# A change to a kernel

A Trainium2 kernel in Tile for eight cores. Each change is traced through the code before it is run; then its result is given, and at the end why.

## The inputs

The reference program's inputs, by name, type and shape, before any split over the cores:

~~~text
x: bfloat16 [32, 512, 64]
adj: bfloat16 [512, 512]
L0_gnn_weight_self: bfloat16 [64, 64]
L0_gnn_weight_neighbor: bfloat16 [64, 64]
L0_gnn_bias: bfloat16 [64]
L1_gnn_net_params: bfloat16 [8192]
L2_gnn_W: bfloat16 [64, 64]
L2_gnn_a: bfloat16 [128]
L3_gnn_Wh: bfloat16 [8, 64, 128]
L3_gnn_bh: bfloat16 [8, 128]
L3_gnn_W_out: bfloat16 [1024, 64]
L3_gnn_b_out: bfloat16 [64]
~~~

## The kernel

This version passes the check below.

~~~python
from concourse import mybir, bass
from concourse.masks import make_identity
F32 = mybir.dt.float32
BF = mybir.dt.bfloat16
F16 = mybir.dt.float16
AF = mybir.ActivationFunctionType
ALU = mybir.AluOpType
AX = mybir.AxisListType
P = 128
T = 4
N = 512
F = 64
H = 8
D = 128
NB = 4
BIG2 = -9000000000000000.0
BIG3 = -1e16
def input_shard_spec():
    return {"x": (("core_a", "core_b", "hbm"), None, None)}
def kernel(tc, ins, outs):
    nc = tc.nc
    V, S, G, PE = nc.vector, nc.scalar, nc.gpsimd, nc.tensor
    out = outs[0]
    with (
        tc.sbuf_pool(name="const", bufs=1) as cp,
        tc.sbuf_pool(name="state", bufs=1) as sp,
        tc.sbuf_pool(name="work", bufs=2) as wp,
        tc.sbuf_pool(name="small", bufs=4) as mp,
        tc.psum_pool(name="ps_s", bufs=3) as ps_s,
        tc.psum_pool(name="ps_t", bufs=2) as ps_t,
        tc.psum_pool(name="ps_a", bufs=2) as ps_a,
        tc.psum_pool(name="ps_o", bufs=1) as ps_o,
    ):
        S.preload_act_table_set("natural_log_exp_and_others")
        adjn = cp.tile([P, T, N], BF, name="adjn")
        nc.sync.dma_start(out=adjn[:], in_=ins["adj"][:, :].rearrange("(p t) m -> p t m", t=T))
        xin = cp.tile([P, NB, T, F], BF, name="xin")
        nc.scalar.dma_start(out=xin[:], in_=ins["x"][:, :, :].rearrange("b (p t) f -> p b t f", t=T))
        Wn = cp.tile([P, F], BF, name="Wn")
        Ws = cp.tile([P, F], BF, name="Ws")
        W1 = cp.tile([P, 2, F], BF, name="W1")
        npv = ins["L1_gnn_net_params"][:].rearrange("(l f g) -> f l g", l=2, f=F)
        W2 = cp.tile([F, 2, F], BF, name="W2")
        WhP = cp.tile([P, H // 2, D], BF, name="WhP")
        wv = ins["L3_gnn_Wh"][:, :, :].rearrange("(i two) c d -> two c i d", two=2)
        for h in range(2):
            sl = slice(h * F, (h + 1) * F)
            nc.sync.dma_start(out=Wn[sl, :], in_=ins["L0_gnn_weight_neighbor"][:, :])
            nc.sync.dma_start(out=Ws[sl, :], in_=ins["L0_gnn_weight_self"][:, :])
            nc.sync.dma_start(out=W1[sl, :, :], in_=npv)
            nc.sync.dma_start(out=WhP[sl, :, :], in_=wv[h])
            nc.scalar.dma_start(out=W2[:, h, :], in_=ins["L2_gnn_W"][:, :])
        b0 = cp.tile([1, 2, F], BF, name="b0")
        b0v = ins["L0_gnn_bias"][:].rearrange("(o f) -> o f", o=1)
        for h in range(2):
            nc.scalar.dma_start(out=b0[:, h, :], in_=b0v)
        a2 = cp.tile([F, 2], BF, name="a2")
        with nc.allow_non_contiguous_dma("small"):
            nc.scalar.dma_start(out=a2[:], in_=ins["L2_gnn_a"][:].rearrange("(k f) -> f k", k=2))
        bhn = cp.tile([H, D], BF, name="bhn")
        nc.scalar.dma_start(out=bhn[:], in_=ins["L3_gnn_bh"][:, :])
        Wout = cp.tile([P, H, F], BF, name="Wout")
        nc.scalar.dma_start(out=Wout[:], in_=ins["L3_gnn_W_out"][:, :].rearrange("(h d) f -> d h f", h=H))
        bout = cp.tile([P, F], BF, name="bout")
        nc.scalar.dma_start(out=bout[:], in_=ins["L3_gnn_b_out"][:].rearrange("(o f) -> o f", o=1).to_broadcast([P, F]))
        idf = cp.tile([P, P], F32, name="idf")
        make_identity(nc, idf[:])
        idb = cp.tile([P, P], BF, name="idb")
        V.tensor_copy(idb[:], idf[:])
        idh = cp.tile([P, P], F16, name="idh")
        V.tensor_copy(idh[:], idf[:])
        nid = cp.tile([P, P], BF, name="nid")
        V.tensor_scalar(nid[:], idf[:], BIG3, None, ALU.mult)
        ones = cp.tile([1, P], BF, name="ones")
        V.memset(ones[:], 1.0)
        eps = cp.tile([P, 1], F32, name="eps")
        V.memset(eps[:], 1e-5)
        def blockdiag(name, src, cols=F):
            t = cp.tile([P, 2, cols], BF, name=name)
            G.memset(t[:], 0.0)
            G.tensor_copy(t[0:F, 0, :], src[0:F, :])
            G.tensor_copy(t[F:P, 1, :], src[F:P, :])
            return t
        bWn = blockdiag("bWn", Wn)
        bWs = blockdiag("bWs", Ws)
        bW1 = [blockdiag("bW1%d" % i, W1[:, i, :]) for i in range(2)]
        adjp = cp.tile([P, T, N], BF, name="adjp")
        for t in range(T):
            V.tensor_copy(adjp[:, t, :].rearrange("p (j q) -> p j q", j=T),
                          adjn[:, t, :].rearrange("p (q j) -> p j q", j=T))
        adjT = cp.tile([P, T, N], BF, name="adjT")
        for j in range(T):
            pt = ps_t.tile([P, 2 * N], BF, name="pt")
            for t in range(T):
                PE.transpose(pt[:, t * P:(t + 1) * P], adjp[:, t, j * P:(j + 1) * P], idb[:])
            if j % 2:
                V.tensor_copy(adjT[:, j, :], pt[:, 0:N])
            else:
                S.copy(adjT[:, j, :], pt[:, 0:N])
        mask3 = cp.tile([P, T, N], F16, name="mask3")
        V.tensor_scalar(mask3[:], adjp[:], 0.0, None, ALU.is_equal)
        mask3b = cp.tile([P, T, N], BF, name="mask3b")
        V.tensor_copy(mask3b[:], mask3[:])
        adjm = cp.tile([P, T, N], BF, name="adjm")
        V.tensor_tensor(adjm[:], adjp[:], mask3b[:], ALU.add)
        mb2 = cp.tile([P, T, N], BF, name="mb2")
        V.tensor_scalar(mb2[:], adjp[:], 0.0, BIG2, ALU.is_le, ALU.mult)
        W2T = cp.tile([P, 2, F], BF, name="W2T")
        G.memset(W2T[:], 0.0)
        pt = ps_t.tile([P, 2 * N], BF, name="pt")
        PE.transpose(pt[:, 0:F], W2[:].rearrange("o k f -> o (k f)"), idb[0:F, 0:F])
        V.tensor_copy(W2T[0:F, 0, :], pt[0:F, 0:F])
        V.tensor_copy(W2T[F:P, 1, :], pt[F:P, 0:F])
        pa = ps_a.tile([P, N], F32, name="pa")
        PE.matmul(pa[:, 0:2], W2[:].rearrange("o k f -> o (k f)"), a2[:], start=True, stop=True)
        wa1 = cp.tile([P, 2], F16, name="wa1")
        V.memset(wa1[:], 0.0)
        V.tensor_copy(wa1[0:F, 0:1], pa[0:F, 0:1])
        V.tensor_copy(wa1[F:P, 1:2], pa[F:P, 0:1])
        wa2c = cp.tile([P, 1], F32, name="wa2c")
        V.tensor_copy(wa2c[:], pa[:, 1:2])
        wa2 = cp.tile([P, P], F16, name="wa2")
        V.tensor_copy(wa2[:], wa2c[:].to_broadcast([P, P]))
        bhT = cp.tile([P, H], F32, name="bhT")
        pt = ps_t.tile([P, 2 * N], BF, name="pt")
        PE.transpose(pt[:, 0:H], bhn[:], idb[0:H, 0:H])
        V.tensor_scalar(bhT[:], pt[:, 0:H], 0.99, None, ALU.mult)
        bhb = cp.tile([P, H], BF, name="bhb")
        V.tensor_copy(bhb[:], pt[:, 0:H])
        crow = cp.tile([1, F], BF, name="crow")
        pa = ps_a.tile([P, N], F32, name="pa")
        for h in range(H):
            PE.matmul(pa[0:1, 0:F], bhb[:, h:h + 1], Wout[:, h, :], start=(h == 0), stop=(h == H - 1))
        V.tensor_scalar(crow[:], pa[0:1, 0:F], 0.01, None, ALU.mult)
        M = cp.tile([P, H // 2, F], BF, name="M")
        A = cp.tile([F, H // 2, P], BF, name="A")
        for i in range(H // 2):
            pt = ps_t.tile([P, 2 * N], BF, name="pt")
            PE.transpose(pt[:, 0:P], WhP[:, i, :], idb[:])
            wt = wp.tile([P, P], BF, name="wt")
            V.tensor_copy(wt[:], pt[:, 0:P])
            pa = ps_a.tile([P, N], F32, name="pa")
            for h in range(2):
                sl = slice(h * F, (h + 1) * F)
                PE.matmul(pa[0:F, sl], wt[:, sl], wt[:, sl], start=True, stop=True)
            V.tensor_copy(A[:, i, :], pa[0:F, 0:P])
            pa = ps_a.tile([P, N], F32, name="pa")
            for h in range(2):
                sl = slice(h * F, (h + 1) * F)
                PE.matmul(pa[sl, 0:F], wt[:, sl], Wout[:, 2 * i + h, :], start=True, stop=True)
            V.tensor_scalar(M[:, i, :], pa[:, 0:F], 0.01, None, ALU.mult)
        rhs = [[cp.tile([P, 8, N], F16, name="rhs%d%d" % (k, e)) for e in range(2)] for k in range(2)]
        Z = [[cp.tile([P, N], BF, name="z%d%d" % (k, e)) for e in range(2)] for k in range(2)]
        for k in range(2):
            for e in range(2):
                dst = slice(F, P) if e == 0 else slice(0, F)
                rv = rhs[k][e][dst, :, :].rearrange("p (t o) n -> p t o n", o=2)
                for o in range(2):
                    nc.sync.dma_start(out=rv[:, :, o, :], in_=mask3[o * F:(o + 1) * F, :, :])
                lo = F if e == 0 else 0
                V.tensor_copy(Z[k][e][dst, :].rearrange("p (k n) -> p k n", n=F),
                              nid[dst, lo:lo + F].unsqueeze(1).to_broadcast([F, 8, F]))
        def layernorm(xv, hv, nb):
            g = nb * T
            s = mp.tile([P, g], F32, name="ln_s")
            V.tensor_reduce(s[:].rearrange("p (b t) -> p b t", t=T), xv, axis=AX.X, op=ALU.add)
            nm = mp.tile([P, g], F32, name="ln_m")
            V.tensor_scalar(nm[:], s[:], -1.0 / F, None, ALU.mult)
            c = wp.tile([P, g, F], F32, name="ln_c")
            cv = c[:].rearrange("p (b t) f -> p b t f", t=T)
            V.tensor_tensor(cv, xv, nm[:].rearrange("p (b t) -> p b t", t=T).unsqueeze(3).to_broadcast([P, nb, T, F]), ALU.add)
            sq = wp.tile([P, g, F], F32, name="ln_q")
            S.activation(sq[:], c[:], AF.Square)
            v = mp.tile([P, g], F32, name="ln_v")
            V.tensor_reduce(v[:], sq[:], axis=AX.X, op=ALU.add)
            lv = mp.tile([P, g], F32, name="ln_l")
            S.activation(lv[:], v[:], AF.Ln, bias=eps[:], scale=1.0 / F)
            r = mp.tile([P, g], F32, name="ln_r")
            S.activation(r[:], lv[:], AF.Exp, scale=-0.5)
            for b in range(nb):
                V.scalar_tensor_tensor(hv[:, b], c[:, b * T:(b + 1) * T, :], 0.0,
                                       r[:, b * T:(b + 1) * T].unsqueeze(2).to_broadcast([P, T, F]), ALU.max, ALU.mult)
        def transpose_pair(src, dst, idn, dt):
            pt = ps_t.tile([P, 2 * N], dt, name="pt")
            for t in range(T):
                PE.transpose(pt[:, t * P:(t + 1) * P], src[:, t, :], idn[:])
            V.tensor_copy(dst[:], pt[:, 0:N])
        def attend(p, rv):
            pts = wp.tile([P, T, T, P], F16, name="pts", bufs=2)
            for u in range(2):
                pt = ps_t.tile([P, 2 * N], F16, name="pt")
                for t in range(2):
                    for j in range(T):
                        PE.transpose(pt[:, (t * T + j) * P:(t * T + j + 1) * P], p[:, 2 * u + t, j * P:(j + 1) * P], idh[:])
                dv = pts[:, 2 * u:2 * u + 2, :, :].rearrange("p t j n -> p (t j n)")
                if u:
                    S.copy(dv, pt[:])
                else:
                    V.tensor_copy(dv, pt[:])
            po = ps_o.tile([P, T, F + 1], F32, name="po")
            for t in range(T):
                for j in range(T):
                    PE.matmul(po[:, t, :], pts[:, t, j, :], rv[:, j, :], start=(j == 0), stop=(j == T - 1))
            return po
        def normalise(po, dst):
            r = mp.tile([P, T], F32, name="rec")
            V.reciprocal(r[:], po[:, :, F])
            V.tensor_tensor(dst, po[:, :, 0:F], r[:].unsqueeze(2).to_broadcast([P, T, F]), ALU.mult)
        def adj_mul(h):
            pa = ps_a.tile([P, N], F32, name="pa")
            for j in range(T):
                PE.matmul(pa[:], h[:, j, :], adjT[:, j, :], start=(j == 0), stop=(j == T - 1))
            return pa
        def prologue(k):
            xv = xin[:, 2 * k:2 * k + 2]
            h = wp.tile([P, T, 2, F], F16, name="h")
            layernorm(xv, h[:].rearrange("p t b f -> p b t f"), 2)
            h2d = h[:].rearrange("p t b f -> p t (b f)")
            hT = wp.tile([P, N], F16, name="hT")
            transpose_pair(h2d, hT, idh, F16)
            pa = adj_mul(h2d)
            ts = wp.tile([P, N], F16, name="ts")
            S.copy(ts[:], pa[:])
            po = ps_a.tile([P, T, 2, F], F32, name="pa")
            for t in range(T):
                o = po[:, t].rearrange("p b f -> p (b f)")
                PE.matmul(o, hT[:, t * P:(t + 1) * P], bWs[:].rearrange("p b f -> p (b f)"), start=True, stop=False)
                PE.matmul(o, ts[:, t * P:(t + 1) * P], bWn[:].rearrange("p b f -> p (b f)"), start=False, stop=False)
                PE.matmul(o, ones[:], b0[:].rearrange("p b f -> p (b f)"), start=False, stop=True)
            x1 = sp.tile([P, 2, T, F], F32, name="x1_%d" % k)
            V.tensor_tensor(x1[:], xv, po[:].rearrange("p t b f -> p b t f"), ALU.add)
            h = wp.tile([P, T, 2, F], F16, name="h")
            layernorm(x1[:], h[:].rearrange("p t b f -> p b t f"), 2)
            pa = adj_mul(h[:].rearrange("p t b f -> p t (b f)"))
            ts = wp.tile([P, N], F16, name="ts")
            S.copy(ts[:], pa[:])
            po = ps_a.tile([P, T, 2, F], F32, name="pa")
            for t in range(T):
                PE.matmul(po[:, t].rearrange("p b f -> p (b f)"), ts[:, t * P:(t + 1) * P],
                          bW1[0][:].rearrange("p b f -> p (b f)"), start=True, stop=True)
            z = wp.tile([P, T, P], BF, name="z")
            S.activation(z[:], po[:].rearrange("p t b f -> p t (b f)"), AF.Relu)
            pa = adj_mul(z)
            tz = wp.tile([P, N], BF, name="tz")
            S.copy(tz[:], pa[:])
            po = ps_a.tile([P, T, 2, F], F32, name="pa")
            for t in range(T):
                PE.matmul(po[:, t].rearrange("p b f -> p (b f)"), tz[:, t * P:(t + 1) * P],
                          bW1[1][:].rearrange("p b f -> p (b f)"), start=True, stop=True)
            x2 = sp.tile([P, 2, T, F], F32, name="x2_%d" % k)
            for b in range(2):
                V.scalar_tensor_tensor(x2[:, b], po[:, :, b, :], 0.0, x1[:, b], ALU.max, ALU.add)
            h = wp.tile([P, T, 2, F], F16, name="h")
            layernorm(x2[:], h[:].rearrange("p t b f -> p b t f"), 2)
            hT = wp.tile([P, N], F16, name="hT")
            transpose_pair(h[:].rearrange("p t b f -> p t (b f)"), hT, idh, F16)
            po = ps_a.tile([P, T, 2, F], F32, name="pa")
            for t in range(T):
                PE.matmul(po[:, t].rearrange("p b f -> p (b f)"), hT[:, t * P:(t + 1) * P],
                          W2T[:].rearrange("p b f -> p (b f)"), start=True, stop=True)
            wh = wp.tile([P, 2, T, F + 1], F16, name="wh")
            G.memset(wh[:, :, :, F:F + 1], 1.0)
            S.copy(wh[:, :, :, 0:F].rearrange("p b t f -> p t b f"), po[:])
            pe1 = ps_a.tile([P, T, 2], F32, name="pa")
            for t in range(T):
                PE.matmul(pe1[:, t, :], hT[:, t * P:(t + 1) * P], wa1[:], start=True, stop=True)
            e1 = mp.tile([P, 2, T], F32, name="e1")
            V.tensor_copy(e1[:].rearrange("p b t -> p t b"), pe1[:])
            x3 = sp.tile([P, 2, T, F], F32, name="x3_%d" % k)
            for b in range(2):
                sl = slice(b * F, (b + 1) * F)
                pb = ps_a.tile([P, N], F32, name="pa")
                PE.matmul(pb[:], wa2[sl, :], hT[sl, :], start=True, stop=True)
                mx = mp.tile([P, T], F32, name="mx2")
                lg = [wp.tile([P, N], F32, name="sc", bufs=10) for t in range(T)]
                for t in range(T):
                    V.tensor_tensor_reduce(lg[t][:], pb[:], mb2[:, t, :], 1.0, -3.0e38, ALU.add, ALU.max, mx[:, t:t + 1])
                m1 = mp.tile([P, T], F32, name="m1")
                V.tensor_tensor(m1[:], mx[:], e1[:, b], ALU.add)
                m2 = mp.tile([P, T], F32, name="m2")
                V.scalar_tensor_tensor(m2[:], m1[:], 0.2, m1[:], ALU.mult, ALU.max)
                nm = mp.tile([P, T], F32, name="nm2")
                V.tensor_scalar(nm[:], m2[:], -1.0, None, ALU.mult)
                c1 = mp.tile([P, T], F32, name="c1")
                V.tensor_tensor(c1[:], e1[:, b], nm[:], ALU.add)
                c2 = mp.tile([P, T], F32, name="c2")
                V.scalar_tensor_tensor(c2[:], e1[:, b], 0.2, nm[:], ALU.mult, ALU.add)
                p = wp.tile([P, T, N], F16, name="p")
                pb2 = wp.tile([P, T, N], F16, name="p2", bufs=1)
                for t in range(T):
                    S.activation(p[:, t, :], lg[t][:], AF.Exp, bias=c1[:, t:t + 1])
                    S.activation(pb2[:, t, :], lg[t][:], AF.Exp, bias=c2[:, t:t + 1], scale=0.2)
                    V.tensor_tensor(p[:, t, :], p[:, t, :], pb2[:, t, :], ALU.max)
                o = attend(p, wh[:, b])
                hp = wp.tile([P, T, F], F32, name="hp")
                normalise(o, hp[:])
                mn = wp.tile([P, T, F], F32, name="mn")
                G.tensor_scalar(mn[:], hp[:], 0.0, None, ALU.min)
                S.activation(mn[:], mn[:], AF.Exp)
                V.scalar_tensor_tensor(x3[:, b], hp[:], 0.0, x2[:, b], ALU.max, ALU.add)
                V.scalar_tensor_tensor(x3[:, b], mn[:], -1.0, x3[:, b], ALU.add, ALU.add)
            return x3
        def softmax_rows(ps_tiles, p):
            mx = mp.tile([P, T], F32, name="mx")
            sc = [wp.tile([P, N], F32, name="sc", bufs=10) for t in range(T)]
            for t in range(T):
                V.tensor_tensor_reduce(sc[t][:], ps_tiles(t)[:], adjm[:, t, :], 1.0, -3.0e38, ALU.mult, ALU.max, mx[:, t:t + 1])
            nm = mp.tile([P, T], F32, name="nm")
            G.tensor_scalar(nm[:], mx[:], -1.0, None, ALU.mult)
            for t in range(T):
                S.activation(p[:, t, :], sc[t][:], AF.Exp, bias=nm[:, t:t + 1])
        def layer3(bi, x3):
            k = bi % 2
            h = wp.tile([P, T, F + 1], F16, name="h3")
            G.memset(h[:, :, F:F + 1], 1.0)
            layernorm(x3.unsqueeze(1), h[:, :, 0:F].unsqueeze(1), 1)
            hh = wp.tile([P, T, 2, F], F16, name="hh")
            G.tensor_copy(hh[:], h[:, :, 0:F].unsqueeze(2).to_broadcast([P, T, 2, F]))
            hT = wp.tile([P, N], F16, name="hT3")
            transpose_pair(hh[:].rearrange("p t b f -> p t (b f)"), hT, idh, F16)
            R = rhs[k]
            for e in range(2):
                sl = slice(e * F, (e + 1) * F)
                nc.sync.dma_start(out=R[e][sl, :, :], in_=hT[sl, :].unsqueeze(1).to_broadcast([F, 8, N]))
            cat = wp.tile([P, H, N], BF, name="cat")
            oTs = [wp.tile([P, N], F16, name="oT", bufs=8) for i in range(H // 2)]
            for i in range(H // 2):
                zz = Z[i % 2]
                pa = ps_a.tile([P, N], F32, name="pa")
                PE.matmul(pa[:], A[:, i, :], hT[0:F, :], start=True, stop=True)
                S.copy(zz[0][0:F, :], pa[0:F, :])
                V.tensor_copy(zz[1][F:P, :], pa[F:P, :])
                on = wp.tile([P, T, 2, F], F16, name="on")
                for e in range(2):
                    def scores(t, e=e):
                        pq = ps_s.tile([P, N], F32, name="pq")
                        for o in range(2):
                            blk = 2 * t + o
                            PE.matmul(pq[o * F:(o + 1) * F, :], zz[e][:, blk * F:(blk + 1) * F], R[e][:, blk, :], start=True, stop=True)
                        return pq
                    p = wp.tile([P, T, N], F16, name="p")
                    softmax_rows(scores, p)
                    po = attend(p, h)
                    normalise(po, on[:, :, e, :])
                oT = oTs[i]
                transpose_pair(on[:].rearrange("p t b f -> p t (b f)"), oT, idh, F16)
                for e in range(2):
                    sl = slice(e * F, (e + 1) * F)
                    pa = ps_a.tile([P, N], F32, name="pa")
                    PE.matmul(pa[:], WhP[sl, i, :], oT[sl, :], start=True, stop=True)
                    hd = 2 * i + e
                    S.activation(cat[:, hd, :], pa[:], AF.Relu, bias=bhT[:, hd:hd + 1], scale=0.99)
            ph = ps_a.tile([P, T, F], F32, name="pa")
            for t in range(T):
                tl = slice(t * P, (t + 1) * P)
                PE.matmul(ph[:, t, :], ones[:], crow[:], start=True, stop=False)
                for i in range(H // 2):
                    PE.matmul(ph[:, t, :], oTs[i][:, tl], M[:, i, :], start=False, stop=False)
                for hd in range(H):
                    PE.matmul(ph[:, t, :], cat[:, hd, tl], Wout[:, hd, :], start=False, stop=(hd == H - 1))
            hl = wp.tile([P, T, 3, F], BF, name="hl")
            V.tensor_copy(hl[:, :, 0, :], ph[:])
            V.tensor_tensor(hl[:, :, 1, :], ph[:], hl[:, :, 0, :], ALU.subtract)
            G.tensor_copy(hl[:, :, 2, :], hl[:, :, 0, :])
            hv = wp.tile([P, T, F + 1], BF, name="hv")
            G.memset(hv[:, :, F:F + 1], 1.0)
            G.tensor_copy(hv[:, :, 0:F], hl[:, :, 0, :])
            t1 = wp.tile([P, N], BF, name="t1")
            transpose_pair(hl[:, :, 0:2, :].rearrange("p t b f -> p t (b f)"), t1, idb, BF)
            t2 = wp.tile([P, N], BF, name="t2")
            transpose_pair(hl[:, :, 1:3, :].rearrange("p t b f -> p t (b f)"), t2, idb, BF)
            def scores2(t):
                pq = ps_s.tile([P, N], F32, name="pq")
                tl = slice(t * P, (t + 1) * P)
                PE.matmul(pq[:], nid[:], mask3b[:, t, :], start=True, stop=False)
                PE.matmul(pq[:], t1[0:F, tl], t1[0:F, :], start=False, stop=False)
                PE.matmul(pq[:], t1[:, tl], t2[:], start=False, stop=True)
                return pq
            p = wp.tile([P, T, N], F16, name="p")
            softmax_rows(scores2, p)
            po = attend(p, hv)
            y = wp.tile([P, T, F], F32, name="y")
            normalise(po, y[:])
            V.tensor_tensor(y[:], y[:], bout[:].unsqueeze(1).to_broadcast([P, T, F]), ALU.add)
            yl = wp.tile([P, T, F], F32, name="yl")
            V.scalar_tensor_tensor(yl[:], y[:], 0.01, y[:], ALU.mult, ALU.max)
            ob = wp.tile([P, T * F], BF, name="ob")
            V.tensor_tensor(ob[:].rearrange("p (t f) -> p t f", t=T), yl[:], x3, ALU.add)
            return ob
        ov = out[:, :, :].rearrange("(r b) (p t) f -> b p r (t f)", b=NB, t=T)
        for k in range(2):
            x3 = prologue(k)
            for b in range(2):
                ob = layer3(2 * k + b, x3[:, b])
                ev = wp.tile([P, 8, T * F], BF, name="ev")
                with tc.collective(replica_groups=[list(range(8))], shared_outs=[ev[:]], sems=1) as cc:
                    (recv,) = cc.sems
                    inc = cc.remote_dma_broadcast_einops(ev[:], ob[:], remote_sem=recv, repeat="R p f -> S p R f")
                    cc.wait_inc(recv, 16, acquire=[ev[:]])
                nc.sync.dma_start(out=ov[2 * k + b], in_=ev[:])
~~~

## The check

Each version is built for the chip and then run in the instruction-level simulator with its race detector on. The run must end, and the outputs must be finite and agree with the reference within bounds. A version can fail by a data race, a semaphore race, a deadlock, NaN or inf, wrong values, a read of memory that it has not written, or a refusal by the build. The simulator fills memory that was never written with NaN and refuses most reads of bytes that still belong to an earlier tile. Tile gives a tile its slot at its first write; tiles of one tag take their slots in the order in which the code first writes them, while other ready work may be reordered; a deadlock over slots is found when the kernel is built.

## Change 1, to the kernel above

~~~diff
--- before.py
+++ after.py
@@ -26,13 +26,12 @@
         tc.sbuf_pool(name="state", bufs=1) as sp,
         tc.sbuf_pool(name="work", bufs=2) as wp,
         tc.sbuf_pool(name="small", bufs=4) as mp,
-        tc.psum_pool(name="ps_s", bufs=3) as ps_s,
-        tc.psum_pool(name="ps_t", bufs=2) as ps_t,
+        tc.psum_pool(name="ps_s", bufs=5) as ps_s,
         tc.psum_pool(name="ps_a", bufs=2) as ps_a,
         tc.psum_pool(name="ps_o", bufs=1) as ps_o,
     ):
         S.preload_act_table_set("natural_log_exp_and_others")
-        adjn = cp.tile([P, T, N], BF, name="adjn")
+        adjn = wp.tile([P, T, N], BF, name="pts", bufs=3)
         nc.sync.dma_start(out=adjn[:], in_=ins["adj"][:, :].rearrange("(p t) m -> p t m", t=T))
         xin = cp.tile([P, NB, T, F], BF, name="xin")
         nc.scalar.dma_start(out=xin[:], in_=ins["x"][:, :, :].rearrange("b (p t) f -> p b t f", t=T))
@@ -90,14 +89,14 @@
                           adjn[:, t, :].rearrange("p (q j) -> p j q", j=T))
         adjT = cp.tile([P, T, N], BF, name="adjT")
         for j in range(T):
-            pt = ps_t.tile([P, 2 * N], BF, name="pt")
+            pt = ps_a.tile([P, 2 * N], BF, name="pa")
             for t in range(T):
                 PE.transpose(pt[:, t * P:(t + 1) * P], adjp[:, t, j * P:(j + 1) * P], idb[:])
             if j % 2:
                 V.tensor_copy(adjT[:, j, :], pt[:, 0:N])
             else:
                 S.copy(adjT[:, j, :], pt[:, 0:N])
-        mask3 = cp.tile([P, T, N], F16, name="mask3")
+        mask3 = wp.tile([P, T, N], F16, name="p", bufs=3)
         V.tensor_scalar(mask3[:], adjp[:], 0.0, None, ALU.is_equal)
         mask3b = cp.tile([P, T, N], BF, name="mask3b")
         V.tensor_copy(mask3b[:], mask3[:])
@@ -107,7 +106,7 @@
         V.tensor_scalar(mb2[:], adjp[:], 0.0, BIG2, ALU.is_le, ALU.mult)
         W2T = cp.tile([P, 2, F], BF, name="W2T")
         G.memset(W2T[:], 0.0)
-        pt = ps_t.tile([P, 2 * N], BF, name="pt")
+        pt = ps_a.tile([P, 2 * N], BF, name="pa")
         PE.transpose(pt[:, 0:F], W2[:].rearrange("o k f -> o (k f)"), idb[0:F, 0:F])
         V.tensor_copy(W2T[0:F, 0, :], pt[0:F, 0:F])
         V.tensor_copy(W2T[F:P, 1, :], pt[F:P, 0:F])
@@ -122,7 +121,7 @@
         wa2 = cp.tile([P, P], F16, name="wa2")
         V.tensor_copy(wa2[:], wa2c[:].to_broadcast([P, P]))
         bhT = cp.tile([P, H], F32, name="bhT")
-        pt = ps_t.tile([P, 2 * N], BF, name="pt")
+        pt = ps_a.tile([P, 2 * N], BF, name="pa")
         PE.transpose(pt[:, 0:H], bhn[:], idb[0:H, 0:H])
         V.tensor_scalar(bhT[:], pt[:, 0:H], 0.99, None, ALU.mult)
         bhb = cp.tile([P, H], BF, name="bhb")
@@ -135,7 +134,7 @@
         M = cp.tile([P, H // 2, F], BF, name="M")
         A = cp.tile([F, H // 2, P], BF, name="A")
         for i in range(H // 2):
-            pt = ps_t.tile([P, 2 * N], BF, name="pt")
+            pt = ps_a.tile([P, 2 * N], BF, name="pa")
             PE.transpose(pt[:, 0:P], WhP[:, i, :], idb[:])
             wt = wp.tile([P, P], BF, name="wt")
             V.tensor_copy(wt[:], pt[:, 0:P])
@@ -181,26 +180,31 @@
                 V.scalar_tensor_tensor(hv[:, b], c[:, b * T:(b + 1) * T, :], 0.0,
                                        r[:, b * T:(b + 1) * T].unsqueeze(2).to_broadcast([P, T, F]), ALU.max, ALU.mult)
         def transpose_pair(src, dst, idn, dt):
-            pt = ps_t.tile([P, 2 * N], dt, name="pt")
+            pt = ps_a.tile([P, 2 * N], dt, name="pa")
             for t in range(T):
                 PE.transpose(pt[:, t * P:(t + 1) * P], src[:, t, :], idn[:])
             V.tensor_copy(dst[:], pt[:, 0:N])
-        def attend(p, rv):
-            pts = wp.tile([P, T, T, P], F16, name="pts", bufs=2)
+        def transpose_p(p, dma):
+            pts = wp.tile([P, T * T, P], F16, name="pts", bufs=3)
+            if dma:
+                nc.sync.dma_start_transpose(out=pts[:], in_=p[:].rearrange("p t m -> p (t m)"))
+                return pts
             for u in range(2):
-                pt = ps_t.tile([P, 2 * N], F16, name="pt")
-                for t in range(2):
-                    for j in range(T):
-                        PE.transpose(pt[:, (t * T + j) * P:(t * T + j + 1) * P], p[:, 2 * u + t, j * P:(j + 1) * P], idh[:])
-                dv = pts[:, 2 * u:2 * u + 2, :, :].rearrange("p t j n -> p (t j n)")
+                pt = ps_s.tile([P, 2 * N], F16, name="pq")
+                for c in range(8):
+                    t, j = 2 * u + c // T, c % T
+                    PE.transpose(pt[:, c * P:(c + 1) * P], p[:, t, j * P:(j + 1) * P], idh[:])
+                dv = pts[:, 8 * u:8 * u + 8, :].rearrange("p c n -> p (c n)")
                 if u:
                     S.copy(dv, pt[:])
                 else:
                     V.tensor_copy(dv, pt[:])
+            return pts
+        def attend(pts, rv):
             po = ps_o.tile([P, T, F + 1], F32, name="po")
             for t in range(T):
                 for j in range(T):
-                    PE.matmul(po[:, t, :], pts[:, t, j, :], rv[:, j, :], start=(j == 0), stop=(j == T - 1))
+                    PE.matmul(po[:, t, :], pts[:, t * T + j, :], rv[:, j, :], start=(j == 0), stop=(j == T - 1))
             return po
         def normalise(po, dst):
             r = mp.tile([P, T], F32, name="rec")
@@ -267,89 +271,106 @@
             e1 = mp.tile([P, 2, T], F32, name="e1")
             V.tensor_copy(e1[:].rearrange("p b t -> p t b"), pe1[:])
             x3 = sp.tile([P, 2, T, F], F32, name="x3_%d" % k)
-            for b in range(2):
-                sl = slice(b * F, (b + 1) * F)
-                pb = ps_a.tile([P, N], F32, name="pa")
-                PE.matmul(pb[:], wa2[sl, :], hT[sl, :], start=True, stop=True)
-                mx = mp.tile([P, T], F32, name="mx2")
-                lg = [wp.tile([P, N], F32, name="sc", bufs=10) for t in range(T)]
-                for t in range(T):
-                    V.tensor_tensor_reduce(lg[t][:], pb[:], mb2[:, t, :], 1.0, -3.0e38, ALU.add, ALU.max, mx[:, t:t + 1])
-                m1 = mp.tile([P, T], F32, name="m1")
-                V.tensor_tensor(m1[:], mx[:], e1[:, b], ALU.add)
-                m2 = mp.tile([P, T], F32, name="m2")
-                V.scalar_tensor_tensor(m2[:], m1[:], 0.2, m1[:], ALU.mult, ALU.max)
-                nm = mp.tile([P, T], F32, name="nm2")
-                V.tensor_scalar(nm[:], m2[:], -1.0, None, ALU.mult)
-                c1 = mp.tile([P, T], F32, name="c1")
-                V.tensor_tensor(c1[:], e1[:, b], nm[:], ALU.add)
-                c2 = mp.tile([P, T], F32, name="c2")
-                V.scalar_tensor_tensor(c2[:], e1[:, b], 0.2, nm[:], ALU.mult, ALU.add)
-                p = wp.tile([P, T, N], F16, name="p")
-                pb2 = wp.tile([P, T, N], F16, name="p2", bufs=1)
-                for t in range(T):
-                    S.activation(p[:, t, :], lg[t][:], AF.Exp, bias=c1[:, t:t + 1])
-                    S.activation(pb2[:, t, :], lg[t][:], AF.Exp, bias=c2[:, t:t + 1], scale=0.2)
-                    V.tensor_tensor(p[:, t, :], p[:, t, :], pb2[:, t, :], ALU.max)
-                o = attend(p, wh[:, b])
-                hp = wp.tile([P, T, F], F32, name="hp")
-                normalise(o, hp[:])
-                mn = wp.tile([P, T, F], F32, name="mn")
-                G.tensor_scalar(mn[:], hp[:], 0.0, None, ALU.min)
-                S.activation(mn[:], mn[:], AF.Exp)
-                V.scalar_tensor_tensor(x3[:, b], hp[:], 0.0, x2[:, b], ALU.max, ALU.add)
-                V.scalar_tensor_tensor(x3[:, b], mn[:], -1.0, x3[:, b], ALU.add, ALU.add)
-            return x3
-        def softmax_rows(ps_tiles, p):
-            mx = mp.tile([P, T], F32, name="mx")
-            sc = [wp.tile([P, N], F32, name="sc", bufs=10) for t in range(T)]
-            for t in range(T):
-                V.tensor_tensor_reduce(sc[t][:], ps_tiles(t)[:], adjm[:, t, :], 1.0, -3.0e38, ALU.mult, ALU.max, mx[:, t:t + 1])
-            nm = mp.tile([P, T], F32, name="nm")
-            G.tensor_scalar(nm[:], mx[:], -1.0, None, ALU.mult)
-            for t in range(T):
-                S.activation(p[:, t, :], sc[t][:], AF.Exp, bias=nm[:, t:t + 1])
-        def layer3(bi, x3):
-            k = bi % 2
-            h = wp.tile([P, T, F + 1], F16, name="h3")
+            return x2, hT, wh, e1, x3
+        def l2_front(st, b, dma):
+            x2, hT, wh, e1, x3 = st
+            sl = slice(b * F, (b + 1) * F)
+            pb = ps_a.tile([P, N], F32, name="pa")
+            PE.matmul(pb[:], wa2[sl, :], hT[sl, :], start=True, stop=True)
+            mx = mp.tile([P, T], F32, name="mx2")
+            lg = [wp.tile([P, N], F32, name="lg", bufs=5) for t in range(T)]
+            for t in range(T):
+                V.tensor_tensor_reduce(lg[t][:], pb[:], mb2[:, t, :], 1.0, -3.0e38, ALU.add, ALU.max, mx[:, t:t + 1])
+            m1 = mp.tile([P, T], F32, name="m1")
+            V.tensor_tensor(m1[:], mx[:], e1[:, b], ALU.add)
+            m2 = mp.tile([P, T], F32, name="m2")
+            V.scalar_tensor_tensor(m2[:], m1[:], 0.2, m1[:], ALU.mult, ALU.max)
+            c1 = mp.tile([P, T], F32, name="c1")
+            V.tensor_tensor(c1[:], e1[:, b], m2[:], ALU.subtract)
+            c2 = mp.tile([P, T], F32, name="c2")
+            V.scalar_tensor_tensor(c2[:], e1[:, b], 0.2, m2[:], ALU.mult, ALU.subtract)
+            p = wp.tile([P, T, N], F16, name="p", bufs=3)
+            pb2 = wp.tile([P, T, N], F16, name="p2", bufs=1)
+            for t in range(T):
+                S.activation(p[:, t, :], lg[t][:], AF.Exp, bias=c1[:, t:t + 1])
+                S.activation(pb2[:, t, :], lg[t][:], AF.Exp, bias=c2[:, t:t + 1], scale=0.2)
+                V.tensor_tensor(p[:, t, :], p[:, t, :], pb2[:, t, :], ALU.max)
+            return transpose_p(p, dma)
+        def l2_back(st, b, pts):
+            x2, hT, wh, e1, x3 = st
+            o = attend(pts, wh[:, b])
+            hp = wp.tile([P, T, F], F32, name="hp")
+            normalise(o, hp[:])
+            mn = wp.tile([P, T, F], F32, name="mn")
+            G.tensor_scalar(mn[:], hp[:], 0.0, None, ALU.min)
+            S.activation(mn[:], mn[:], AF.Exp)
+            V.scalar_tensor_tensor(x3[:, b], hp[:], 0.0, x2[:, b], ALU.max, ALU.add)
+            V.scalar_tensor_tensor(x3[:, b], mn[:], -1.0, x3[:, b], ALU.add, ALU.add)
+        def softmax_rows(ps_tile, p):
+            for t in range(T):
+                pq = ps_tile(t)
+                mx = mp.tile([P, 1], F32, name="mx", bufs=8)
+                V.tensor_tensor_reduce(pq[:], pq[:], adjm[:, t, :], 1.0, -3.0e38, ALU.mult, ALU.max, mx[:])
+                nm = mp.tile([P, 1], F32, name="nm", bufs=8)
+                G.tensor_scalar(nm[:], mx[:], -1.0, None, ALU.mult)
+                S.activation(p[:, t, :], pq[:], AF.Exp, bias=nm[:])
+        class Batch:
+            pass
+        def l3_start(bi, x3):
+            B = Batch()
+            B.bi, B.x3 = bi, x3
+            h = wp.tile([P, T, F + 1], F16, name="h3", bufs=3)
             G.memset(h[:, :, F:F + 1], 1.0)
             layernorm(x3.unsqueeze(1), h[:, :, 0:F].unsqueeze(1), 1)
             hh = wp.tile([P, T, 2, F], F16, name="hh")
             G.tensor_copy(hh[:], h[:, :, 0:F].unsqueeze(2).to_broadcast([P, T, 2, F]))
             hT = wp.tile([P, N], F16, name="hT3")
             transpose_pair(hh[:].rearrange("p t b f -> p t (b f)"), hT, idh, F16)
-            R = rhs[k]
+            B.R = rhs[bi % 2]
             for e in range(2):
                 sl = slice(e * F, (e + 1) * F)
-                nc.sync.dma_start(out=R[e][sl, :, :], in_=hT[sl, :].unsqueeze(1).to_broadcast([F, 8, N]))
-            cat = wp.tile([P, H, N], BF, name="cat")
-            oTs = [wp.tile([P, N], F16, name="oT", bufs=8) for i in range(H // 2)]
-            for i in range(H // 2):
-                zz = Z[i % 2]
-                pa = ps_a.tile([P, N], F32, name="pa")
-                PE.matmul(pa[:], A[:, i, :], hT[0:F, :], start=True, stop=True)
-                S.copy(zz[0][0:F, :], pa[0:F, :])
-                V.tensor_copy(zz[1][F:P, :], pa[F:P, :])
-                on = wp.tile([P, T, 2, F], F16, name="on")
-                for e in range(2):
-                    def scores(t, e=e):
-                        pq = ps_s.tile([P, N], F32, name="pq")
-                        for o in range(2):
-                            blk = 2 * t + o
-                            PE.matmul(pq[o * F:(o + 1) * F, :], zz[e][:, blk * F:(blk + 1) * F], R[e][:, blk, :], start=True, stop=True)
-                        return pq
-                    p = wp.tile([P, T, N], F16, name="p")
-                    softmax_rows(scores, p)
-                    po = attend(p, h)
-                    normalise(po, on[:, :, e, :])
-                oT = oTs[i]
-                transpose_pair(on[:].rearrange("p t b f -> p t (b f)"), oT, idh, F16)
+                nc.sync.dma_start(out=B.R[e][sl, :, :], in_=hT[sl, :].unsqueeze(1).to_broadcast([F, 8, N]))
+            B.h, B.hT = h, hT
+            B.cat = wp.tile([P, H, N], BF, name="cat")
+            B.oT = [wp.tile([P, N], F16, name="oT", bufs=8) for i in range(H // 2)]
+            B.on = {}
+            return B
+        def l3_q(B, i):
+            zz = Z[i % 2]
+            pa = ps_a.tile([P, N], F32, name="pa")
+            PE.matmul(pa[:], A[:, i, :], B.hT[0:F, :], start=True, stop=True)
+            zs = wp.tile([P, N], BF, name="zs")
+            S.copy(zs[:], pa[:])
+            G.tensor_copy(zz[0][0:F, :], zs[0:F, :])
+            G.tensor_copy(zz[1][F:P, :], zs[F:P, :])
+        def head_front(B, hd, dma):
+            i, e = hd // 2, hd % 2
+            zz = Z[i % 2]
+            def scores(t):
+                pq = ps_s.tile([P, N], F32, name="pq")
+                for o in range(2):
+                    blk = 2 * t + o
+                    PE.matmul(pq[o * F:(o + 1) * F, :], zz[e][:, blk * F:(blk + 1) * F], B.R[e][:, blk, :], start=True, stop=True)
+                return pq
+            p = wp.tile([P, T, N], F16, name="p", bufs=3)
+            softmax_rows(scores, p)
+            return transpose_p(p, dma)
+        def head_back(B, hd, pts):
+            i, e = hd // 2, hd % 2
+            po = attend(pts, B.h)
+            if e == 0:
+                B.on[i] = wp.tile([P, T, 2, F], F16, name="on")
+            normalise(po, B.on[i][:, :, e, :])
+            if e == 1:
+                transpose_pair(B.on[i][:].rearrange("p t b f -> p t (b f)"), B.oT[i], idh, F16)
                 for e in range(2):
                     sl = slice(e * F, (e + 1) * F)
                     pa = ps_a.tile([P, N], F32, name="pa")
-                    PE.matmul(pa[:], WhP[sl, i, :], oT[sl, :], start=True, stop=True)
-                    hd = 2 * i + e
-                    S.activation(cat[:, hd, :], pa[:], AF.Relu, bias=bhT[:, hd:hd + 1], scale=0.99)
+                    PE.matmul(pa[:], WhP[sl, i, :], B.oT[i][sl, :], start=True, stop=True)
+                    h2 = 2 * i + e
+                    S.activation(B.cat[:, h2, :], pa[:], AF.Relu, bias=bhT[:, h2:h2 + 1], scale=0.99)
+        def out_front(B, dma):
+            cat, oTs = B.cat, B.oT
             ph = ps_a.tile([P, T, F], F32, name="pa")
             for t in range(T):
                 tl = slice(t * P, (t + 1) * P)
@@ -365,6 +386,7 @@
             hv = wp.tile([P, T, F + 1], BF, name="hv")
             G.memset(hv[:, :, F:F + 1], 1.0)
             G.tensor_copy(hv[:, :, 0:F], hl[:, :, 0, :])
+            B.hv = hv
             t1 = wp.tile([P, N], BF, name="t1")
             transpose_pair(hl[:, :, 0:2, :].rearrange("p t b f -> p t (b f)"), t1, idb, BF)
             t2 = wp.tile([P, N], BF, name="t2")
@@ -376,25 +398,67 @@
                 PE.matmul(pq[:], t1[0:F, tl], t1[0:F, :], start=False, stop=False)
                 PE.matmul(pq[:], t1[:, tl], t2[:], start=False, stop=True)
                 return pq
-            p = wp.tile([P, T, N], F16, name="p")
+            p = wp.tile([P, T, N], F16, name="p", bufs=3)
             softmax_rows(scores2, p)
-            po = attend(p, hv)
+            return transpose_p(p, dma)
+        def out_back(B, pts, ob):
+            po = attend(pts, B.hv)
             y = wp.tile([P, T, F], F32, name="y")
             normalise(po, y[:])
-            V.tensor_tensor(y[:], y[:], bout[:].unsqueeze(1).to_broadcast([P, T, F]), ALU.add)
+            G.tensor_tensor(y[:], y[:], bout[:].unsqueeze(1).to_broadcast([P, T, F]), ALU.add)
             yl = wp.tile([P, T, F], F32, name="yl")
             V.scalar_tensor_tensor(yl[:], y[:], 0.01, y[:], ALU.mult, ALU.max)
-            ob = wp.tile([P, T * F], BF, name="ob")
-            V.tensor_tensor(ob[:].rearrange("p (t f) -> p t f", t=T), yl[:], x3, ALU.add)
-            return ob
-        ov = out[:, :, :].rearrange("(r b) (p t) f -> b p r (t f)", b=NB, t=T)
-        for k in range(2):
-            x3 = prologue(k)
-            for b in range(2):
-                ob = layer3(2 * k + b, x3[:, b])
-                ev = wp.tile([P, 8, T * F], BF, name="ev")
-                with tc.collective(replica_groups=[list(range(8))], shared_outs=[ev[:]], sems=1) as cc:
-                    (recv,) = cc.sems
-                    inc = cc.remote_dma_broadcast_einops(ev[:], ob[:], remote_sem=recv, repeat="R p f -> S p R f")
-                    cc.wait_inc(recv, 16, acquire=[ev[:]])
-                nc.sync.dma_start(out=ov[2 * k + b], in_=ev[:])
+            V.tensor_tensor(ob.rearrange("p (t f) -> p t f", t=T), yl[:], B.x3, ALU.add)
+        obs = [sp.tile([P, NB - 1, T * F], BF, name="ob0"), sp.tile([P, 1, T * F], BF, name="ob1")]
+        ov = out[:, :, :].rearrange("(r b) (p t) f -> p r b (t f)", b=NB, t=T)
+        def exchange(ob, b0, nb):
+            ev = sp.tile([P, 8, nb * T * F], BF, name="ev%d" % b0)
+            with tc.collective(replica_groups=[list(range(8))], shared_outs=[ev[:]], sems=1) as cc:
+                (recv,) = cc.sems
+                cc.remote_dma_broadcast_einops(ev[:], ob[:].rearrange("p b f -> p (b f)"), remote_sem=recv, repeat="R p f -> S p R f")
+                cc.wait_inc(recv, 16, acquire=[ev[:]])
+            for b in range(nb):
+                nc.sync.dma_start(out=ov[:, :, b0 + b, :], in_=ev[:, :, b * T * F:(b + 1) * T * F])
+        pending = []
+        def step(front, back):
+            r = front()
+            while pending:
+                pending.pop(0)()
+            pending.append(lambda: back(r))
+        def flush():
+            while pending:
+                pending.pop(0)()
+        st = {0: prologue(0)}
+        Bs = {}
+        def l2_unit(b, dma):
+            s_ = st[b // 2]
+            step(lambda: l2_front(s_, b % 2, dma), lambda r: l2_back(s_, b % 2, r))
+        def out_unit(b, dma):
+            ob = obs[b // (NB - 1)][:, b % (NB - 1), :]
+            step(lambda: out_front(Bs[b], dma), lambda r: out_back(Bs[b], r, ob))
+        l2_unit(0, True)
+        l2_unit(1, True)
+        flush()
+        for b in range(NB):
+            dma = b < NB - 1
+            if b not in Bs:
+                Bs[b] = l3_start(b, st[b // 2][4][:, b % 2])
+                l3_q(Bs[b], 0)
+            for hd in range(H):
+                if hd % 2 == 0 and hd < H - 2:
+                    l3_q(Bs[b], hd // 2 + 1)
+                if hd == 6 and b < NB - 1:
+                    Bs[b + 1] = l3_start(b + 1, st[(b + 1) // 2][4][:, (b + 1) % 2])
+                    l3_q(Bs[b + 1], 0)
+                step(lambda: head_front(Bs[b], hd, dma), lambda r, B=Bs[b], hd=hd: head_back(B, hd, r))
+                if hd == 2 and b > 0:
+                    out_unit(b - 1, True)
+                if b == 0 and hd == 2:
+                    st[1] = prologue(1)
+                if b == 0 and hd in (4, 5):
+                    l2_unit(hd - 2, True)
+                if b == NB - 1 and hd == 4:
+                    exchange(obs[0], 0, NB - 1)
+        out_unit(NB - 1, False)
+        flush()
+        exchange(obs[1], NB - 1, 1)
~~~

### Trace

1. The hunks, in order.
 - Pools: `ps_t` is removed and `ps_s` goes from 3 to 5 buffers.
 - `adjn` moves to `wp` tag `pts`, and `mask3` to `wp` tag `p`, both with 3 buffers.
 - All former `pt` tiles move to `ps_a` tag `pa`.
 - `attend` is split: `transpose_p` fills `pts` by DMA transpose on SP, or by PE through tag `pq`.
 - Layer 2 becomes `l2_front`/`l2_back`; logits use tag `lg` (5), and `nm2` disappears.
 - `softmax_rows` works in place in PSUM; `mx` and `nm` are `[P, 1]` with 8 buffers.
 - `layer3` becomes `l3_start`, `l3_q`, `head_front`, `head_back`, `out_front` and `out_back`; `zs` is new, and `h3` has 3 buffers.
 - `obs` and `ev0`/`ev3` live in `sp`; four exchanges become two. A one-deep `pending` list drives the order.

2. PSUM: before, 3+2+2+1 = 8 banks; after, 5+2+1 = 8. A `[P, 2 * N]` 2-byte tile is 2048 bytes, one bank, as is `[P, N]` F32. Exactly full.

3. SBUF, with tiles rounded to 32 bytes. Before: `const` 75,968, `state` 12,288, `work` 119,488, `small` 1,920, total 209,664. Changes: `adjn` and `mask3` −8,192; third `pts` and `p` +8,192; `sc` −20,480; `lg` +10,240; `zs` +2,048; `h3` +544; `ev` 16,384 − 8,192; `ob` 2,048 − 1,024; `small` +128. Net +1,696, total 211,360. The Trainium skill gives about 208 KiB usable, so about 1.4 KiB remains.

4. Can two buffers of `pa` deadlock? In the `A`/`M` loop, `pt` is copied to `wt` before the first `pa`, which is copied to `A` before the second is written. In `out_front`, `ph` is last read by `V.tensor_tensor(hl[:, :, 1, :], ph[:], ...)`, before `transpose_pair` writes its tile. In `prologue`, each `pa` is evacuated before its consumer produces another. `pb` in `l2_front` is alone through four reductions. No point needs three live tiles.

5. `pq`: four score tiles per head, each freed by its own `S.activation(p[:, t, :], pq[:], ...)`. With `dma` false, two transpose tiles follow in the same tag and depend only on `p`. None waits for a later tile. Closed.

6. In-place reduction: `V.tensor_tensor_reduce(pq[:], pq[:], adjm[:, t, :], ...)`. Is this legal? There is one PSUM input and one SBUF input, and the output is 4-byte, as the skill's PSUM page requires of a VectorE write. Input and output coincide exactly in F32, which keeps one element per step. ScalarE reads `pq` after the write through Tile's dependency. The mask product and maximum are the same arithmetic as before. `nm` is made by GpSimd from SBUF `mx`, not from PSUM.

7. DMA transpose layout: the input is `p` as [128, 2048] F16 and the output `[P, 16, 128]`. Block c = t·4+j holds columns 128c to 128c+127, so `pts[q, c, n]` = p[n, 128c+q]. `attend` reads `pts[:, t * T + j, :]`; t=0,j=0 is c=0, t=2,j=1 is c=9, t=3,j=3 is c=15. The PE path agrees: u=1, c=7 gives t=3, j=3, stored at 15. The DMA page's conditions hold: 2-byte dtype, SBUF destination, 128 partitions, HWDGE issue, 32-byte alignment. All transposes come from SP, one stream.

8. Do the closures bind late? `step` runs `front()` immediately, so free `b`, `hd` and `dma` have current values. Head backs bind `B=Bs[b], hd=hd`; `l2_unit` and `out_unit` bind their own parameters. `r` is local to each `step` call. Correct results reach each back.

9. Order of producers. `l2_unit(0)`, `l2_unit(1)` and `flush()` fill both halves of `x3_0`. At b=0, hd=2, `st[1]` is set; layer-2 units 2 and 3 run after heads 4 and 5. The unit-3 back pops in head 6's step, before `Bs[2]` starts at b=1, hd=6. Note that `Bs[1]`, started at b=0, hd=6, reads only `x3_0`.

10. Z and R reuse. At hd=0, `l3_q(...,1)` writes `Z[1]`; at hd=2, `Z[0]`, whose readers, heads 0 and 1, are already emitted. At hd=6, batch b+1 writes `Z[0]` while heads 6 and 7 use `Z[1]`. `rhs[(b+1) % 2]` was last read by batch b−1. The new `zs` copies touch matching partitions, 0–63 and 64–127, leaving the `nid` halves intact.

11. Rotating tags held across batches. `cat` (2): batch b is read in `out_front` after head 2 of b+1; the `cat` of b+2 is first written in a back of b+2. `oT` (8) holds two batches of four. `h3` needs two of three. `hT3` of b is last read by `l3_q(...,3)` at hd=4, before b+1 starts. `pts` needs at most two of three; `adjn` and `mask3` end in setup, `mask3` after its eight DMAs. `hT` and `wh` of `st[0]` are finished before `prologue(1)`. No cycle appears.

12. Softmax constants: `c1` = e1−m2 and `c2` = 0.2·e1−m2, equal to the former sums with `nm`.

13. Exchange. `obs` indices: b=0,1,2 give `ob0[:, 0..2]`, b=3 gives `ob1[:, 0]`. `out_unit(2)` is issued after head 2 of b=3; its back pops in head 3's step, so `ob0` is full before hd=4. Each `ev0` row is 768 elements; the output takes slices of 256 into `ov[:, :, b, :]`, matching `p r (t f)`. `wait_inc(recv, 16, ...)` is per collective and each has its own `ev`, so no buffer is rewritten while being read.

14. Can transposes overlap remote writes? The hang page warns of that pairing. In b=3, `dma` is false and `out_unit(3, False)` uses PE; the last DMA transpose, of `out_unit(2, True)`, is read by the back that completes `ob0`, so a core's own send follows all its transposes. Whether a ready signal can leave early, letting a peer's write arrive during a transpose, rests on the collective's builder, whose lines are left out. A peer's broadcast still needs that peer's readiness from everyone.

15. Weighing: no certain fault is found. The riskiest new access is the SP transpose into `pts`; its block order is closed by `pts[:, t * T + j, :]`, and its separation from the exchange by `dma = b < NB - 1` for the heads and, for `out_unit(2, True)`, by the back that completes `ob0`. Thin SBUF slack and the unseen ready signal leave some doubt. The forecast is a pass.

Verdict before the run: it passes the check (chance of passing: 75 in 100).

### Result

The version read memory that it had not written, or went out of bounds.

~~~text
concourse.bass_interp.WorkerFailure: Worker process crashed during simulation: 1 (exit code 1), 2 (exit code 1), 3 (exit code 1), 4 (exit code 1), 5 (exit code 1), 6 (exit code 1), 7 (exit code 1), 8 (exit code 1)
Worker 1 raised RuntimeError: Attempt to read data for sbuf tensor oT_2628 (id: 544) accessed memory that's potentially conflicting with
- oT_1260 (line 335, id: 286)
(The other workers' errors are in this exception's `raised`, and on stderr.)
~~~

## Trying a fix

The message says that a read of `oT_2628` met bytes still held for `oT_1260`; line 335 is printed beside the latter. `step` calls `front()` before it pops the pending back. Head 7 of batch 3 leaves its back pending, and `out_unit(NB - 1, False)` follows at once. So `out_front` reads `oTs[3]`, `cat[:, 6]` and `cat[:, 7]`, which only that back writes. `oT` has 8 slots for 16 tiles, so the pair is likely `B.oT[3]` of batches 3 and 1. Earlier batches are safe: their `out_unit(b - 1, True)` comes after head 2 of the next batch. The repair must run the back first. A `flush()` at this call does so and leaves the other overlaps alone; the other fronts and exchanges have their producers emitted.

~~~diff
--- before.py
+++ after.py
@@ -460,4 +460,5 @@
                 if b == NB - 1 and hd == 4:
                     exchange(obs[0], 0, NB - 1)
+        flush()
         out_unit(NB - 1, False)
         flush()
~~~

With the added `flush()`, head 7's back writes `B.oT[3]` and both `cat` columns before the final `out_front` reads them. It allocates nothing new, so PSUM stays at 8 banks and SBUF at the 211,360 bytes of step 3. Its `pts` is consumed before the next is made. The remaining risk is a fault that the crash hid: an arriving remote write beside a DMA transpose, or the in-place PSUM reduction. A pass is likelier. Chance of passing: 85 in 100.

The patched version passed the check.

The run confirms that emitting head 7's back before the last `out_front` removes the failure; the patched version was not run on a chip. The patch cures the fault: the producer now precedes its reader, and the order it adds is what that read needs. No part of the change is given up. Moving the last `out_unit` after the existing `flush()` does not help by itself, since its own back would then still be pending at the last `exchange`.

## Why change 1 failed

The rule that decides the case is in `step`: `r = front()` comes before `pending.pop(0)()`. A front may therefore read nothing that the back still pending has to write, and the last `out_front` did.

Before the change, the loop over `i` in `layer3` wrote every `oTs[i]` and `cat[:, hd, :]` before `ph` was formed.

A chip would be harmed: the emitted order forms batch 3's `ph` partly from stale bytes, those of `oTs[3]`, `cat[:, 6]` and `cat[:, 7]` (not run).

The trace in hindsight. Step 9, "Order of producers", followed `x3_0` and `st[1]` but never asked who writes `oT` and `cat` before `out_front` reads them.

Step 11 then stated a general order, "batch b is read in `out_front` after head 2 of b+1". That is false for b = 3, which has no next batch. Step 8 noted that "`step` runs `front()` immediately" but used it only for closure values.

Writing out the last trip would have shown it: pending = [back of head 7], then `out_front(Bs[3])`, then the pop. Step 15's "no certain fault is found" fell with this.

Step 1's "All former `pt` tiles move to `ps_a` tag `pa`" is too wide: the `pt` of `attend` became the `pq` tile of `transpose_p` in `ps_s`, as its next lines say; this played no part in the failure. The count of SBUF growth in step 3, +1,696 bytes, stands on recount. The doubt in step 14 about transposes and remote writes was no fault in this result, and the patched version passed with that code unchanged.

To carry over. When a change defers back halves through a one-deep pending list, trace the last trip: each front that reads a deferred result must come after its producer has been popped, by an earlier step or by a flush, including the unit after the loop.
